# A change to a kernel

A Trainium2 kernel in raw Bass. Each change is traced through the code before it is run; then its result is given, and at the end why.

## The inputs

From the reference program:

~~~python
kernel_name = 'mk_recurrent_d1_jaxref_r8_88a42d'
~~~

The reference program's inputs, by name, type and shape:

~~~text
L0_attn_hidden_states: float32 [8, 512, 256]
L0_attn_Wq: float32 [256, 32, 64]
L0_attn_bq: float32 [32, 64]
L0_attn_Wk: float32 [256, 8, 64]
L0_attn_bk: float32 [8, 64]
L0_attn_Wv: float32 [256, 8, 64]
L0_attn_bv: float32 [8, 64]
L0_attn_Wo: float32 [32, 64, 256]
L0_attn_bo: float32 [256]
L0_attn_sinks: float32 [32]
L0_ffn_weight: float32 [256, 256]
L0_ffn_weight_scale: float32 []
L0_ffn_bias: float32 [256]
~~~

## The kernel

This version passes the check below. Parts that the changes do not touch are left out, as marked.

~~~python
from contextlib import ExitStack
import numpy as np
import concourse.bass as bass
import concourse.mybir as mybir
F32 = mybir.dt.float32
F32R = mybir.dt.float32r
BF16 = mybir.dt.bfloat16
U32 = mybir.dt.uint32
ALU = mybir.AluOpType
ACT = mybir.ActivationFunctionType
AX = mybir.AxisListType
P = 128
BATCH, SEQ, M = 8, 512, 256
HEADS, KV, D = 32, 8, 64
GROUP = HEADS // KV
TILES = SEQ // P
KT = M // P
HALF = D // 2
QUAD = P // HALF
QUADS = KV // QUAD
STEPS = BATCH * KV
NR = GROUP
DV = D + 1
V_SLOTS = KV + 1
W_K, W_V, W_Q = 0, QUADS * 2 * P, QUADS * 2 * P + KV * D
W_ALL = W_Q + KV * 2 * P
WINDOW = 128
WAVELENGTH = 150000.0
SCALE = D ** -0.25
LN_EPS = 1e-5
FP8_MAX, SCALE_EPS = 448.0, 1e-7
MASKED = -1e30
LOWEST = -3e38
EXPONENT_BITS = 0x7F800000
FP8_MIN_NORMAL = 2.0 ** -6
ROUND_TO_4_BITS = 1.5 * 2.0 ** 20
NP = 6
SIGMOID_LOWEST = -87.0
W_CHUNKS, O_CHUNKS = 3 * KT, 4
N_CHUNKS = W_CHUNKS + O_CHUNKS + 1
FFN_CHUNK = W_CHUNKS + 1
ROWS = (BATCH - 1) * TILES
CHUNK_ORDER = (0, 1, 2, 3, 6, 4, 7, 5, 8, 9, 10)
Q_IN = 16 * 2
K_HIGH_IN = 16 * 4
K_LOW_IN = 16 * 2
BLOCKS = [[k for k in (t - 1, t + 1, t) if 0 <= k < TILES] for t in range(TILES)]
FIRST = [sum(len(b) for b in BLOCKS[:t]) for t in range(TILES + 1)]
CUT = [sum(len(b) - 1 for b in BLOCKS[:t]) for t in range(TILES + 1)]
NB, NCUT = FIRST[-1], CUT[-1]
def upto(eng, sem, count):
    if count > 0:
        eng.wait_ge(sem, count)
def stand_apart(eng, passed):
    eng.sem_inc(passed, 1)
def back(step, q, n):
    return (step, q - n) if q >= n else (step - 1, q - n + TILES)
def high_count(n):
    return CHUNK_ORDER.index(n) + 1
def low_count(n):
    return CHUNK_ORDER.index(n) - KT + 1
def real(step):
    return 0 <= step < STEPS
def window(q):
    k0 = max(q - 1, 0)
    return k0, (min(q + 1, TILES - 1) - k0 + 1) * P
def chunk_at(n, k, q):
    if (k, q) in ((1, 2), (1, 3)):
        return ("k", 2 * n + 1, q - 2) if 0 <= n < BATCH else None
    if (k, q) in ((5, 3), (6, 1)):
        return ("k", 2 * n + 2, k - 5) if 0 <= n and n + 1 < BATCH else None
    if k == KV - 1 and q >= 1:
        return ("v", n + 1, q - 1) if n + 1 < BATCH else None
    if (k, q) == (0, 1):
        return ("v", n, TILES - 1) if 0 <= n < BATCH else None
    if n == 0 and (k, q) in ((4, 1), (4, 2)):
        return ("xq", 0, q - 1)
    if (k, q) == (0, 2):
        return ("xq", n, 1) if 1 <= n < BATCH else None
    if (k, q) == (5, 2):
        return ("x", n + 1, 1) if n + 1 < BATCH else None
    return None
def ffn_at(n, k, q):
    slots = ((5, 0), (6, 0)) if n == 0 else ((1, 0), (1, 2))
    return slots.index((k, q)) if 0 <= n < BATCH and (k, q) in slots else None
def heads_at(it, q):
    return (0, 2, 1, 3) if it >= 0 and q == 0 or it >= 0 and chunk_at(it // KV, it % KV, q) is not None else (0, 1, 2, 3)
def gated_window_attention(nc, x, w_all, b_q, b_k, b_v, w_o, b_o, sinks, w_ffn, w_scale, b_ffn, rope_cos, rope_sin,
# ... lines 89 to 92 left out
    with ExitStack() as ctx:
        def sb(name, shape, dt):
            return ctx.enter_context(nc.sbuf_tensor(name, shape, dt))
# ... lines 96 to 101 left out
        q_bias = sb("q_bias", [P, 2 * KV], F32)
# ... lines 103 to 106 left out
        cos = sb("cos", [P, SEQ], F32)
        sin = sb("sin", [P, SEQ], F32)
# ... lines 109 to 135 left out
        q_even = sb("q_even", [P, SEQ], F32)
        ident_raw = q_even[:, 0:P]
        q_odd = sb("q_odd", [P, SEQ], F32)
        q_first = sb("q_first", [P, SEQ], F32)
        q_second = sb("q_second", [P, SEQ], F32)
        q_first_hi = sb("q_first_hi", [P, SEQ], F32)
        q_second_hi = sb("q_second_hi", [P, SEQ], F32)
# ... lines 143 to 163 left out
        def bank(name):
            return ctx.enter_context(nc.psum_tensor(name, [P, 512], F32))
        ring = [bank(f"ring{i}") for i in range(3)]
        score = [bank(f"score{i}") for i in range(2)]
# ... lines 168 to 170 left out
        def sem(name):
            return ctx.enter_context(nc.semaphore(name))
        s_const_in = sem("const_in")
        s_turn_in = sem("turn_in")
# ... lines 175 to 218 left out
        s_q_pe = sem("q_pe")
        s_even_done = sem("even_done")
        s_odd_done = sem("odd_done")
        s_rope = sem("rope")
# ... lines 223 to 259 left out
        turns = [(k_bias[:, :], b_k), (cos[:, :], rope_cos), (sin[:, :], rope_sin), (q_bias[:, :], b_q)]
# ... lines 261 to 273 left out
        def raw(n):
            return spare[chunk_at_first[n]]
        def first_x(m):
            return spare[x_at_first[m - 1]].rearrange("p (t m) -> p t m", m=M)
        @block.sync
        def _(sp):
            def load_first_x(m):
                sp.dma_start(first_x(m), x_rows[m]).then_inc(first_x_in[m - 1], 16)
            def load_chunk(n):
                sp.dma_start(raw(n), chunks[n][0]).then_inc(chunk_in[n], 16)
            def keys_high_in(t):
                quad, r = t // QUAD, slice(t % QUAD, P, QUAD)
                sp.wait_ge(s_k_hi, 2 * quad + 2)
                upto(sp, s_score_pe, NB * (t - 2))
                upto(sp, s_kT_high_in, K_HIGH_IN * t)
                for row, part in ((0, k_first_hi), (HALF, k_second_hi), (D, k_first_hi), (D + HALF, k_second_hi)):
                    sp.dma_start(kT_high[row:row + HALF, t % 3, :].bitcast(F32), part[r, :]).then_inc(s_kT_high_in, 16)
            def keys_low_in(t):
                quad, r = t // QUAD, slice(t % QUAD, P, QUAD)
                sp.wait_ge(s_k_lo, 2 * quad + 2)
                upto(sp, s_score_pe, NB * (t - 2))
                upto(sp, s_kT_low_in, K_LOW_IN * t)
                for row, part in ((0, k_first), (HALF, k_second)):
                    sp.dma_start(kT_low[row:row + HALF, t % 3, :].bitcast(F32), part[r, :]).then_inc(s_kT_low_in, 16)
            def queries_in(a, second):
                row, low, high, ready, done = (HALF, q_second, q_second_hi, s_second_lo, s_qT_second_in) if second else \
                    (0, q_first, q_first_hi, s_first_lo, s_qT_first_in)
                upto(sp, s_score_pe, NB * (a - 1))
                sp.wait_ge(ready, a + 1)
                upto(sp, done, Q_IN * a)
                sp.dma_start(qT_full[row:row + HALF, a % 2, :, :].bitcast(F32), low[:, :]).then_inc(done, 16)
                sp.dma_start(qT_full[D + row:D + row + HALF, a % 2, :, :].bitcast(F32), high[:, :]).then_inc(done, 16)
            def highs_in(b):
                sp.wait_ge(s_qT_first_in, Q_IN * (b + 1))
                sp.wait_ge(s_qT_second_in, Q_IN * (b + 1))
                upto(sp, s_qT_high_in, 16 * b)
                sp.dma_start(qT_high[0:D, b % 2, :, :].bitcast(F32), qT_full[D:2 * D, b % 2, :, :].bitcast(F32)) \
                    .then_inc(s_qT_high_in, 16)
            def result(n, j):
                sp.wait_ge(s_fin_done, n * 2 + j + 1)
                sp.dma_start(out_t[n][:, 2 * j:2 * j + 2, :], x_res[:, 2 * j:2 * j + 2, :]).then_inc(s_out_put, 16)
# ... lines 315 to 370 left out
            for dst, src in turns:
                sp.dma_start(dst, src).then_inc(s_turn_in, 16)
            load_first_x(1)
            for dst, src in consts:
                sp.dma_start(dst, src).then_inc(s_const_in, 16)
            sp.wait_ge(s_w_lo_done, 1)
            load_first_x(2)
# ... lines 378 to 392 left out
            sp.wait_ge(s_out_put, 32 * BATCH)
        @block.gpsimd
        def _(pool):
            nc.gpsimd.memset(ident_raw, 0.0).then_inc(s_id_memset, 1)
            nc.gpsimd.memset(mask[:, :], 0.0).then_inc(s_id_memset, 1)
            nc.gpsimd.memset(eps_all[:, :], LN_EPS).then_inc(s_id_memset, 1)
            nc.gpsimd.memset(minus_half_all[:, :], -0.5).then_inc(s_id_memset, 1)
            nc.gpsimd.memset(v[:, :, :, :], 1.0).then_inc(s_id_memset, 1)
            pool.wait_ge(s_id_memset, 5)
            nc.gpsimd.affine_select(out=ident_raw, in_=ident_raw, compare_op=ALU.not_equal, fill=1.0, base=0,
                                    pattern=[[-1, P]], channel_multiplier=1).then_inc(s_id_ready, 1)
            nc.gpsimd.affine_select(out=mask[:, 0:P], in_=mask[:, 0:P], compare_op=ALU.is_ge, fill=MASKED, base=0,
                                    pattern=[[1, P]], channel_multiplier=-1).then_inc(s_id_ready, 1)
            nc.gpsimd.affine_select(out=mask[:, 2 * P:], in_=mask[:, 2 * P:], compare_op=ALU.is_ge, fill=MASKED,
                                    base=0, pattern=[[-1, P]], channel_multiplier=1).then_inc(s_id_ready, 1)
            def rstd_of(i):
                pool.wait_ge(s_ln_stat, i + 1)
                nc.gpsimd.tensor_tensor(rstd[:, :], moments[:, :, 1], eps_all[:, 0:TILES], ALU.add).then_inc(s_ln_eps, 1)
                pool.wait_ge(s_ln_eps, i + 1)
                nc.gpsimd.tensor_tensor(rstd[:, :], rstd[:, :], minus_half_all[:, 0:TILES], ALU.pow).then_inc(s_ln_rstd, 1)
            def rows_rstd(first, last):
                pool.wait_ge(s_row_stat, last)
                i = slice((first - 1) * TILES, last * TILES)
                nc.gpsimd.tensor_tensor(x_rstd[:, i], x_moments[:, i, 1], eps_all[:, i], ALU.add).then_inc(s_row_eps, 1)
                pool.wait_ge(s_row_eps, 2 if first > 1 else 1)
                nc.gpsimd.tensor_tensor(x_rstd[:, i], x_rstd[:, i], minus_half_all[:, i], ALU.pow) \
                    .then_inc(s_row_rstd, 1)
            def chunk_low(n):
                pool.wait_ge(s_w_hi_done, high_count(n))
                _, hi, lo = chunks[n]
                nc.gpsimd.tensor_tensor(lo, raw(n), hi.bitcast(F32), ALU.subtract).then_inc(s_late_lo_done, 1)
            def turn_even(a):
                pool.wait_ge(s_even_done, a)
                upto(pool, s_qT_first_in, Q_IN * a)
                upto(pool, s_qT_second_in, Q_IN * a)
                nc.gpsimd.tensor_tensor(q_first[:, :], q_even[:, :], cos[:, :], ALU.mult).then_inc(s_rope, 1)
                nc.gpsimd.tensor_tensor(q_second[:, :], q_even[:, :], sin[:, :], ALU.mult).then_inc(s_rope, 1)
            def turn_odd(a):
                pool.wait_ge(s_odd_done, a)
                nc.gpsimd.tensor_tensor(q_second_hi[:, :], q_odd[:, :], sin[:, :], ALU.mult).then_inc(s_rope, 1)
                pool.wait_ge(s_rope, 6 * a + 3)
                nc.gpsimd.tensor_tensor(q_first[:, :], q_first[:, :], q_second_hi[:, :], ALU.subtract) \
                    .then_inc(s_rope, 1)
            def turn_rest(a):
                nc.gpsimd.tensor_tensor(q_odd[:, :], q_odd[:, :], cos[:, :], ALU.mult).then_inc(s_rope, 1)
                pool.wait_ge(s_rope, 6 * a + 5)
                nc.gpsimd.tensor_tensor(q_second[:, :], q_second[:, :], q_odd[:, :], ALU.add).then_inc(s_rope, 1)
            def first_sums():
                pool.wait_ge(s_rope, 3)
                nc.gpsimd.tensor_tensor(q_first[:, :], q_first[:, :], q_second_hi[:, :], ALU.subtract) \
                    .then_inc(s_rope, 1)
                pool.wait_ge(s_rope, 5)
                nc.gpsimd.tensor_tensor(q_second[:, :], q_second[:, :], q_odd[:, :], ALU.add).then_inc(s_rope, 1)
            def first_low(a):
                pool.wait_ge(s_first_hi, a + 1)
                nc.gpsimd.tensor_tensor(q_first[:, :], q_first[:, :], q_first_hi[:, :], ALU.subtract) \
                    .then_inc(s_first_lo, 1)
            def second_low(a):
                pool.wait_ge(s_second_hi, a + 1)
                nc.gpsimd.tensor_tensor(q_second[:, :], q_second[:, :], q_second_hi[:, :], ALU.subtract) \
                    .then_inc(s_second_lo, 1)
            def keys_sum(quad):
                pool.wait_ge(s_k_turned, 4 * quad + 4)
                nc.gpsimd.tensor_tensor(k_first[:, :], k_first[:, :], k_first_hi[:, :], ALU.subtract) \
                    .then_inc(s_k_summed, 1)
                nc.gpsimd.tensor_tensor(k_second[:, :], k_second[:, :], k_second_hi[:, :], ALU.add) \
                    .then_inc(s_k_summed, 1)
            def keys_low(quad):
                pool.wait_ge(s_k_hi, 2 * quad + 2)
                nc.gpsimd.tensor_tensor(k_first[:, :], k_first[:, :], k_first_hi[:, :], ALU.subtract) \
                    .then_inc(s_k_lo, 1)
                nc.gpsimd.tensor_tensor(k_second[:, :], k_second[:, :], k_second_hi[:, :], ALU.subtract) \
                    .then_inc(s_k_lo, 1)
            def finish(n, j):
                pool.wait_ge(s_gated, n * 2 + j + 1)
                pool.wait_ge(s_res_got, 16 * n + 16)
                nc.gpsimd.tensor_tensor(x_res[:, 2 * j:2 * j + 2, :], x_res[:, 2 * j:2 * j + 2, :],
                                        gate[:, 2 * j:2 * j + 2, :], ALU.add).then_inc(s_fin_done, 1)
            def cut(c, q):
                for n, k in enumerate(BLOCKS[q]):
                    if k == q:
                        continue
                    pool.wait_ge(s_exp_done, NB * c + FIRST[q] + n + 1)
                    sign = 1 if k > q else -1
                    pr = prob[:, q % 2 * 3 + n, :].rearrange("p (h n) -> p h n", h=GROUP)
                    stand_apart(pool, s_pool_passed)
                    nc.gpsimd.affine_select(out=pr, in_=pr, compare_op=ALU.is_ge, fill=0.0, base=0,
                                            pattern=[[0, GROUP], [sign, P]], channel_multiplier=-sign) \
                        .then_inc(s_cut_done, 1)
            def step(it):
# ... lines 483 to 486 left out
                for q in range(TILES):
# ... lines 488 to 495 left out
                    if q == 1 and real(a):
                        turn_even(a)
                        turn_odd(a)
                    if (k, q) in ((2, 0), (6, 2)) and new_keys:
                        keys_sum(quad)
                    if (k, q) == (2, 0) and new_keys:
                        keys_low(quad)
                    if q == 2 and real(a):
                        first_low(a)
                        turn_rest(a)
                    if q == 3 and real(a):
                        second_low(a)
# ... lines 508 to 513 left out
                        chunk_low(FFN_CHUNK)
                    if it == 0 and q == 3:
                        chunk_low(5)
                    if it == 1 and q == 0:
                        rows_rstd(1, 4)
                    if it == 1 and q == 3:
                        chunk_low(8)
                    if it == 3 and q == 0:
                        chunk_low(9)
                    if it == 3 and q == 3:
                        chunk_low(10)
            rstd_of(0)
            chunk_low(2)
            chunk_low(3)
            keys_sum(0)
            first_sums()
            first_low(0)
            second_low(0)
            keys_low(0)
            chunk_low(6)
            turn_even(1)
            turn_odd(1)
            turn_rest(1)
            first_low(1)
            second_low(1)
            for it in range(STEPS + 1):
                step(it)
        @block.scalar
        def _(act):
            def chunk_high(n):
                act.wait_ge(chunk_in[n], 16)
                if n == FFN_CHUNK:
                    act.wait_ge(s_const_in, 16 * len(consts))
                    nc.scalar.activation(raw(n), raw(n), ACT.Copy, scale=scale_w[:, 0:1]).then_inc(s_w_scaled, 1)
                    act.wait_ge(s_w_scaled, 1)
                nc.scalar.activation(chunks[n][1], raw(n), ACT.Copy).then_inc(s_w_hi_done, 1)
            act.wait_ge(s_id_ready, 3)
            nc.scalar.activation(ident_b[:, :], ident_raw, ACT.Copy).then_inc(s_id_ready, 1)
            nc.scalar.activation(ident_r[:, :], ident_raw, ACT.Copy).then_inc(s_id_ready, 1)
            def x_high(m, k):
                act.wait_ge(s_xT_pe, m * KT + k + 1)
                nc.scalar.activation(xT_hi[:, k, :], ring[2 - k][:, :], ACT.Copy).then_inc(s_xT_hi_done, 1)
            def xq_turned(m, k):
                act.wait_ge(s_xqT_pe, m * KT + k + 1)
                nc.scalar.activation(xqT[:, k, :], ring[2 - k if m else 1][:, :], ACT.Copy).then_inc(s_xqT_done, 1)
            def scale_x(m):
                act.wait_ge(s_inv_ready, 1)
                act.wait_ge(s_xn_done, m + 1)
                act.wait_ge(s_xT_pe, m * KT + KT)
                nc.scalar.activation(x_in[:, :, :], x_in[:, :, :], ACT.Copy, scale=inv_scale[:, 0:1]) \
                    .then_inc(s_x_scaled, 1)
            def ffn_exp(n, j):
                act.wait_ge(s_ffn_clamped, n * 2 + j + 1)
                e = ffn_e if n else ffn_e_first
                nc.scalar.activation(e[:, :, :], e[:, :, :], ACT.Exp, scale=-1.0) \
                    .then_inc(s_ffn_exp, 1)
            def exps(c, q, n):
                act.wait_ge(s_score_pe, NB * c + FIRST[q] + n + 1)
                nc.scalar.activation(prob[:, q % 2 * 3 + n, :], score[(FIRST[q] + n) % 2][:, :], ACT.Exp) \
                    .then_inc(s_exp_done, 1)
            def even_out(a):
                act.wait_ge(s_q_pe, 2 * a + 1)
                act.wait_ge(s_rope, 6 * (a - 1) + 2)
                nc.scalar.activation(q_even[:, :], ring[1][:, :], ACT.Identity,
                                     bias=q_bias[:, a % KV * 2:a % KV * 2 + 1]).then_inc(s_even_done, 1)
            def odd_out(a):
                act.wait_ge(s_q_pe, 2 * a + 2)
                upto(act, s_rope, 6 * a)
                nc.scalar.activation(q_odd[:, :], ring[1][:, :], ACT.Identity,
                                     bias=q_bias[:, a % KV * 2 + 1:a % KV * 2 + 2]).then_inc(s_odd_done, 1)
            def first_high(a):
                act.wait_ge(s_rope, 6 * a + (4 if a else 5))
                nc.scalar.activation(q_first_hi[:, :].bitcast(F32R), q_first[:, :], ACT.Copy).then_inc(s_first_hi, 1)
            def second_high(a):
                act.wait_ge(s_rope, 6 * a + 6)
                nc.scalar.activation(q_second_hi[:, :].bitcast(F32R), q_second[:, :], ACT.Copy) \
                    .then_inc(s_second_hi, 1)
            def keys_first_high(quad):
                act.wait_ge(s_k_summed, 2 * quad + 2)
                nc.scalar.activation(k_first_hi[:, :].bitcast(F32R), k_first[:, :], ACT.Copy).then_inc(s_k_hi, 1)
            def keys_second_high(quad):
                nc.scalar.activation(k_second_hi[:, :].bitcast(F32R), k_second[:, :], ACT.Copy).then_inc(s_k_hi, 1)
            def max_rows(s, pair):
                act.wait_ge(s_max_turned_pe, 2 * s + pair + 1)
                for h in range(GROUP):
                    last = nc.scalar.activation(qT_high[D:D + NR, s % 2, h, pair * 2 * P:(pair + 1) * 2 * P],
                                                ring[2][0:NR, 0:2 * P], ACT.Copy, scale=ident[0:NR, h:h + 1])
                last.then_inc(s_max_rows_done, 1)
            def sinks_out(s, pair):
                act.wait_ge(s_neg_done, 2 * s + pair + 1)
                for h in range(GROUP):
                    col = s % KV * GROUP + h
                    last = nc.scalar.activation(sink_exp[:, s % 2, 2 * pair:2 * pair + 2, h],
                                                neg_parts[:, pair, :, h].bitcast(F32), ACT.Exp,
                                                bias=sink[:, col:col + 1])
                last.then_inc(s_sink_done, 1)
            def negated(s, pair):
                act.wait_ge(s_max_done, TILES * GROUP * s + 2 * GROUP * (pair + 1))
                upto(act, s_max_turned_pe, 2 * s + pair - 1)
                nc.scalar.activation(neg_parts[:, pair, :, :], row_max[:, pair, :, :], ACT.Copy, scale=-1.0) \
                    .then_inc(s_neg_done, 1)
            def o_high(c, q):
                act.wait_ge(s_oT_pe, TILES * c + q + 1)
                nc.scalar.activation(oT_hi[:, q % 2, :], ring[2][:, 0:KT * P], ACT.Copy).then_inc(s_oT_hi_done, 1)
            def step(it):
                n, k = it // KV, it % KV
                a, b = it + 2, it + 1
                quad = 2 * n + 1 + k // 4
                for q in range(TILES):
                    other = chunk_at(n, k, q)
                    if it == 0 and q == 0:
                        act.wait_ge(s_late_lo_done, low_count(6))
                        act.wait_ge(s_row_done, 2)
                    if q == 0 and real(a):
                        even_out(a)
                    if real(it):
                        exps(it, q, 0)
                        exps(it, q, 1)
                    if q == 0 and real(a):
                        odd_out(a)
                    if q == 1 and real(it):
                        max_rows(it, 1)
# ... lines 636 to 642 left out
                    if other is not None and other[0] == "xq":
                        if n:
                            xq_turned(n, 0)
                        xq_turned(n, other[2])
                    if real(it) and len(BLOCKS[q]) > 2:
                        exps(it, q, 2)
                    if q == 1 and real(it):
# ... lines 650 to 676 left out
                        chunk_high(10)
                    if it == 3 and q == 1:
                        scale_x(0)
                    if it in (5, 6) and q == (1 if it == 5 else 3):
                        ffn_exp(0, it - 5)
                    if (k, q) in ((2, 2), (4, 2)) and 1 <= n < BATCH:
                        ffn_exp(n, k // 2 - 1)
                    if (k, q) == (6, 0) and 1 <= n + 1 < BATCH:
                        scale_x(n + 1)
            chunk_high(0)
            chunk_high(1)
            chunk_high(2)
            for k in range(KT):
                x_high(0, k)
            chunk_high(3)
            keys_first_high(0)
            keys_second_high(0)
            first_high(0)
            second_high(0)
            for it in range(-1, STEPS + 1):
                step(it)
        @block.vector
        def _(dve):
            def statistics(buf, tiles):
                for t in tiles:
                    nc.vector.bn_stats(stats[:, t, :], buf[:, t, :]).then_inc(s_ln_bn, 1)
            def moments_of(i):
                upto(dve, s_xn_done, i)
                for t in range(TILES):
                    dve.wait_ge(s_ln_bn, TILES * i + t + 1)
                    stand_apart(dve, s_dve_passed)
                    last = nc.vector.bn_aggr(moments[:, t, :], stats[:, t, :])
                last.then_inc(s_ln_stat, 1)
            def normalise(i, buf, tiles):
                dve.wait_ge(s_ln_rstd, i + 1)
                for t in tiles:
                    last = nc.vector.tensor_scalar(buf[:, t, :], buf[:, t, :], moments[:, t, 0:1], rstd[:, t:t + 1],
                                                   ALU.subtract, ALU.mult)
                if TILES - 1 in tiles:
                    last.then_inc(s_xn_done, 1)
            def survey_spread(m):
                buf, i = first_x(m), (m - 1) * TILES
                dve.wait_ge(first_x_in[m - 1], 16)
                if m == 1:
                    dve.wait_ge(s_ln_stat, 1)
                else:
                    dve.wait_ge(s_row_stat, m - 1)
                for t in range(TILES):
                    nc.vector.bn_stats(stats[:, t, :], buf[:, t, :]).then_inc(s_row_bn, 1)
                for t in range(TILES):
                    dve.wait_ge(s_row_bn, i + t + 1)
                    stand_apart(dve, s_dve_passed)
                    last = nc.vector.bn_aggr(x_moments[:, i + t, :], stats[:, t, :])
                last.then_inc(s_row_stat, 1)
            def survey_max(m):
                i = (m - 1) * TILES
                nc.vector.tensor_reduce(x_ends[:, i:i + TILES], first_x(m), AX.X, ALU.max)
            def survey_min(m):
                i = ROWS + (m - 1) * TILES
                nc.vector.tensor_reduce(x_ends[:, i:i + TILES], first_x(m), AX.X, ALU.min).then_inc(s_row_done, 1)
            def widest_first():
                nc.vector.tensor_reduce(x_ends[:, 2 * ROWS:], x_in[:, :, :], AX.XY, ALU.max,
                                        apply_absolute_value=True).then_inc(s_row_self, 1)
            def widest():
                dve.wait_ge(s_row_rstd, 2)
                dve.wait_ge(s_row_done, BATCH - 1)
                ends = x_ends[:, 0:2 * ROWS].rearrange("p (a i) -> p a i", a=2)
                mean = x_moments[:, :, 0:1].rearrange("p i a -> p a i").broadcast_to([P, 2, ROWS])
                rstds = x_rstd[:, :].rearrange("p (a i) -> p a i", a=1).broadcast_to([P, 2, ROWS])
                nc.vector.tensor_tensor(ends, ends, mean, ALU.subtract).then_inc(s_row_self, 1)
                dve.wait_ge(s_row_self, 2)
                nc.vector.tensor_tensor(ends, ends, rstds, ALU.mult).then_inc(s_row_self, 1)
                dve.wait_ge(s_row_self, 3)
                nc.vector.tensor_reduce(amax[:, :], x_ends[:, :], AX.X, ALU.max, apply_absolute_value=True) \
                    .then_inc(s_amax_done, 1)
            def chunk_low(n):
                dve.wait_ge(s_w_hi_done, high_count(n))
                _, hi, lo = chunks[n]
                nc.vector.tensor_tensor(lo, raw(n), hi.bitcast(F32), ALU.subtract).then_inc(s_w_lo_done, 1)
            def exponents(m, j):
                dve.wait_ge(s_x_scaled, m + 1)
                if j:
                    dve.wait_ge(s_xq_done, 2 * m + 1)
                val, big = x_in[:, 2 * j:2 * j + 2, :], ffn_e[:, :, :]
                nc.vector.tensor_scalar(big.bitcast(U32), val.bitcast(U32), EXPONENT_BITS, None,
                                        ALU.bitwise_and).then_inc(s_quant_self, 1)
                dve.wait_ge(s_quant_self, 6 * m + 3 * j + 1)
                nc.vector.tensor_scalar(big, big, FP8_MIN_NORMAL, ROUND_TO_4_BITS, ALU.max, ALU.mult) \
                    .then_inc(s_quant_self, 1)
            def quantise(m, j):
                val, big = x_in[:, 2 * j:2 * j + 2, :], ffn_e[:, :, :]
                dve.wait_ge(s_quant_self, 6 * m + 3 * j + 2)
                nc.vector.tensor_tensor(val, val, big, ALU.add).then_inc(s_quant_self, 1)
            def quantised(m, j):
                val, big = x_in[:, 2 * j:2 * j + 2, :], ffn_e[:, :, :]
                dve.wait_ge(s_quant_self, 6 * m + 3 * j + 3)
                upto(dve, s_xqT_pe, KT * m)
                nc.vector.tensor_tensor(xq[:, 2 * j:2 * j + 2, :], val, big, ALU.subtract).then_inc(s_xq_done, 1)
            def x_low(m, k):
                dve.wait_ge(s_xT_hi_done, KT * m + k + 1)
                nc.vector.tensor_tensor(xT_lo[:, k, :], ring[2 - k][:, :], xT_hi[:, k, :].bitcast(F32),
                                        ALU.subtract).then_inc(s_xT_lo_done, 1)
            def ffn_bias_on(n, j):
                upto(dve, s_fin_done, (n - 1) * 2 + j + 1)
                dve.wait_ge(s_ffn_pe, n * 2 + j + 1)
                nc.vector.tensor_tensor(gate[:, 2 * j:2 * j + 2, :],
                                        ring[2][:, :].rearrange("p (t m) -> p t m", t=2),
                                        ffn_bias[:, :].rearrange("p (a m) -> p a m", a=1)
                                        .broadcast_to([P, 2, M]), ALU.add).then_inc(s_ffn_z, 1)
            def ffn_clamp(n, j):
                dve.wait_ge(s_ffn_z, n * 2 + (2 if n else j + 1))
                dve.wait_ge(s_xq_done, n * 2 + 2)
                upto(dve, s_gate_done, n * 2 + j)
                e = ffn_e if n else ffn_e_first
                nc.vector.tensor_scalar(e[:, :, :], gate[:, 2 * j:2 * j + 2, :], SIGMOID_LOWEST, None,
                                        ALU.max).then_inc(s_ffn_clamped, 1)
            def ffn_one_more(n, j):
                dve.wait_ge(s_ffn_exp, n * 2 + j + 1)
                e = ffn_e if n else ffn_e_first
                nc.vector.tensor_scalar(e[:, :, :], e[:, :, :], 1.0, None, ALU.add).then_inc(s_ffn_sum, 1)
            def ffn_invert(n, j, part):
                if part == 0:
                    dve.wait_ge(s_ffn_sum, n * 2 + j + 1)
                e = (ffn_e if n else ffn_e_first)[:, part // 2, part % 2 * P:(part % 2 + 1) * P]
                nc.vector.reciprocal(e, e).then_inc(s_ffn_inverse, 1)
            def ffn_gate(n, j):
                dve.wait_ge(s_ffn_inverse, n * 8 + j * 4 + 4)
                pair = gate[:, 2 * j:2 * j + 2, :]
                e = ffn_e if n else ffn_e_first
                nc.vector.tensor_tensor(pair, pair, e[:, :, :], ALU.mult).then_inc(s_gate_done, 1)
            def gated(n, j):
                if j == 0:
# ... lines 809 to 814 left out
                nc.vector.tensor_tensor(sums, acc[j][:, :].rearrange("p (t m) -> p t m", t=2),
                                        out_bias[:, :].rearrange("p (a m) -> p a m", a=1).broadcast_to([P, 2, M]),
                                        ALU.add).then_inc(s_fin_read, 1)
                dve.wait_ge(s_fin_read, n * 2 + j + 1)
                nc.vector.tensor_tensor(pair, sums, pair, ALU.mult).then_inc(s_gated, 1)
            def keys_turn(quad, odd):
                dve.wait_ge(s_k_pe, 2 * quad + odd + 1)
                bank = ring[0] if quad == 0 and odd else ring[1]
                b = k_bias[:, quad % QUADS * 2 + odd:quad % QUADS * 2 + odd + 1]
                if odd:
                    parts = ((k_first_hi, sin), (k_second_hi, cos))
                else:
                    upto(dve, s_kT_high_in, K_HIGH_IN * QUAD * quad)
                    upto(dve, s_kT_low_in, K_LOW_IN * QUAD * quad)
                    parts = ((k_first, cos), (k_second, sin))
                for dst, turn in parts:
                    nc.vector.scalar_tensor_tensor(dst[:, :], bank[:, :], b, turn[:, :], ALU.add, ALU.mult) \
                        .then_inc(s_k_turned, 1)
            def first_queries_turn(odd):
                dve.wait_ge(s_q_pe, odd + 1)
                parts = ((q_second_hi, sin), (q_odd, cos)) if odd else ((q_first, cos), (q_second, sin))
                for dst, turn in parts:
                    nc.vector.scalar_tensor_tensor(dst[:, :], score[odd][:, :], q_bias[:, odd:odd + 1], turn[:, :],
                                                   ALU.add, ALU.mult).then_inc(s_rope, 1)
            def values(m, t):
                dve.wait_ge(s_v_pe, TILES * m + t + 1)
                bank = (pv_bank, acc[0], ring[2], ring[1])[t] if m == 0 else ring[1]
                last = KV - 1 + m % 2
                nc.vector.tensor_tensor(v[:, 0:KV - 1, t, 0:D],
                                        bank[:, 0:(KV - 1) * D].rearrange("p (g d) -> p g d", d=D),
                                        v_bias[:, 0:(KV - 1) * D].rearrange("p (g d) -> p g d", d=D), ALU.add)
                nc.vector.tensor_tensor(v[:, last, t, 0:D], bank[:, (KV - 1) * D:], v_bias[:, (KV - 1) * D:],
                                        ALU.add).then_inc(s_v_done, 1)
            def maximum(b, q, h, order):
                dve.wait_ge(s_max_pe, TILES * GROUP * b + GROUP * q + order.index(h) + 1)
                if q % 2 == 0 and h == 0:
                    upto(dve, s_neg_done, 2 * b + q // 2 - 2 + 1)
                k0, cols = window(q)
                m0 = (k0 - q + 1) * P
                stand_apart(dve, s_dve_passed)
                col = b % KV * GROUP + h
                nc.vector.tensor_tensor_reduce(junk[:, h % 2, 0:cols], ring[h % 2][:, 0:cols], mask[:, m0:m0 + cols],
                                               1.0, sink[:, col:col + 1], ALU.add, ALU.max,
                                               row_max[:, q // 2, q % 2, h:h + 1]).then_inc(s_max_done, 1)
            def normalised(c, q):
                i = TILES * c + q
                dve.wait_ge(s_sink_done, 2 * c + q // 2 + 1)
                dve.wait_ge(s_pv_pe, i + 1)
                nc.vector.tensor_tensor(den[:, :], pv[:, :, D], sink_exp[:, c % 2, q, :], ALU.add) \
                    .then_inc(s_norm_self, 1)
                dve.wait_ge(s_norm_self, 2 * i + 1)
                nc.vector.reciprocal(rden[:, :], den[:, :]).then_inc(s_norm_self, 1)
                dve.wait_ge(s_norm_self, 2 * i + 2)
                upto(dve, s_oT_pe, i)
                nc.vector.tensor_tensor(o_norm[:, :, :], pv[:, :, 0:D],
                                        rden[:, :].rearrange("p (h a) -> p h a", a=1).broadcast_to([P, GROUP, D]),
                                        ALU.mult).then_inc(s_norm_done, 1)
            def o_low(c, q):
                dve.wait_ge(s_oT_hi_done, TILES * c + q + 1)
                nc.vector.tensor_tensor(oT_lo[:, q % 2, :], ring[2][:, 0:KT * P], oT_hi[:, q % 2, :].bitcast(F32),
                                        ALU.subtract).then_inc(s_oT_lo_done, 1)
            def largest():
                dve.wait_ge(s_amax_pe, 1)
                nc.vector.tensor_reduce(scale_row[:, 0:1], ring[2][0:1, 0:P], AX.X, ALU.max).then_inc(s_amax_self, 1)
                dve.wait_ge(s_amax_self, 1)
                nc.vector.tensor_scalar(scale_row[:, 1:2], scale_row[:, 0:1], 1.0 / FP8_MAX, SCALE_EPS, ALU.mult,
                                        ALU.max).then_inc(s_amax_self, 1)
                dve.wait_ge(s_amax_self, 2)
                nc.vector.reciprocal(scale_row[:, 2:3], scale_row[:, 1:2]).then_inc(s_amax_self, 1)
            def scale_out():
                dve.wait_ge(s_scale_pe, 1)
                nc.vector.tensor_copy(inv_scale[:, :], ring[2][:, 0:1]).then_inc(s_inv_ready, 1)
            def beside(it, n, k, q):
                m = n + 1
# ... lines 889 to 1033 left out
                        maximum(r, tile, 3, order)
                    if real(back(it, q, 1)[0]):
                        normalised(*back(it, q, 1))
            nc.vector.memset(kT_low[D:D + 32, :, :].bitcast(F32), 1.0).then_inc(s_ones_ready, 1)
            dve.wait_ge(s_x_got, 16)
            statistics(x_in, range(TILES))
            moments_of(0)
            normalise(0, x_in, range(TILES))
            chunk_low(0)
            chunk_low(1)
            x_low(0, 0)
            x_low(0, 1)
            dve.wait_ge(s_turn_in, 16 * len(turns))
            keys_turn(0, 0)
            keys_turn(0, 1)
            first_queries_turn(0)
            first_queries_turn(1)
            survey_spread(1)
            survey_max(1)
            survey_min(1)
            dve.wait_ge(s_const_in, 16 * len(consts))
            for t in range(TILES - 1):
                values(0, t)
            for m in range(2, 3):
                survey_spread(m)
                survey_max(m)
                survey_min(m)
            for it in range(-1, STEPS + 1):
                step(it)
        @block.tensor
        def _(pe):
            def turn_x(m, k):
                for t in range(TILES):
                    last = nc.tensor.transpose(ring[2 - k][:, t * P:(t + 1) * P], x_in[:, t, k * P:(k + 1) * P],
                                               ident[:, :])
                last.then_inc(s_xT_pe, 1)
            def turn_xq(m, k):
                for t in range(TILES):
                    last = nc.tensor.matmul(ring[2 - k if m else 1][:, t * P:(t + 1) * P], xq[:, t, k * P:(k + 1) * P],
                                            ident_b[:, :], start=True, stop=True)
                last.then_inc(s_xqT_pe, 1)
            def ffn(n, j):
                pe.wait_ge(s_xqT_done, n * KT + KT)
                if n == 0:
                    pe.wait_ge(s_late_lo_done, low_count(FFN_CHUNK))
                for t in range(2):
                    tile = 2 * j + t
                    for k in range(KT):
                        for part in (ffn_hi, ffn_lo):
                            last = nc.tensor.matmul(ring[2][:, t * M:(t + 1) * M], xqT[:, k, tile * P:(tile + 1) * P],
                                                    part[:, k * M:(k + 1) * M], start=(k == 0 and part is ffn_hi),
                                                    stop=(k == KT - 1 and part is ffn_lo))
                last.then_inc(s_ffn_pe, 1)
            def project(col, done, bank):
                products = [(w, xs, k) for k in range(KT)
                            for w, xs in ((w_hi, xT_hi), (w_lo, xT_hi), (w_hi, xT_lo))]
                for n, (w, xs, k) in enumerate(products):
                    last = nc.tensor.matmul(bank[:, :], w[:, k, col:col + P], xs[:, k, :], start=(n == 0),
                                            stop=(n == len(products) - 1))
                last.then_inc(done, 1)
            def project_values(t, bank):
                products = [(xs, w, k) for k in range(KT)
                            for xs, w in ((xT_hi, w_hi), (xT_hi, w_lo), (xT_lo, w_hi))]
                for n, (xs, w, k) in enumerate(products):
                    last = nc.tensor.matmul(bank[:, :], xs[:, k, t * P:(t + 1) * P], w[:, k, W_V:W_V + KV * D],
                                            start=(n == 0), stop=(n == len(products) - 1))
                last.then_inc(s_v_pe, 1)
            def turn_over(count):
                for _ in range(count):
                    nc.tensor.matmul(acc[1][:, :], ident_r[:, :], xT_hi[:, 0, :], start=True, stop=True)
            def warm(count):
                for _ in range(count):
                    nc.tensor.matmul(acc[1][:, 0:P], ident_r[:, :], ident_r[:, :], start=True, stop=True)
            def queries(a, odd):
                if a == 0:
                    pe.wait_ge(s_late_lo_done, low_count(3))
                elif odd:
                    pe.wait_ge(s_even_done, a)
                else:
                    upto(pe, s_max_done, TILES * GROUP * (a - 1) - GROUP)
                    if a == 1:
                        pe.wait_ge(s_k_turned, 2)
                    if a == 4:
                        pe.wait_ge(s_late_lo_done, low_count(5))
                project(W_Q + (a % KV * 2 + odd) * P, s_q_pe, ring[1] if a else score[odd])
            def turn_max(s, pair):
                pe.wait_ge(s_neg_done, 2 * s + pair + 1)
                upto(pe, s_max_rows_done, 2 * s + pair)
                if s == 0 and pair == 0:
                    pe.wait_ge(s_v_done, TILES - 1)
                for t in range(2):
                    last = nc.tensor.matmul(ring[2][0:NR, t * P:(t + 1) * P], neg_parts[:, pair, t, :], ident_r[:, :],
                                            start=True, stop=True)
                last.then_inc(s_max_turned_pe, 1)
            def score_rows(b, q, h, it, slot, order):
                if q == 0 and h == 0:
                    pe.wait_ge(s_qT_first_in, Q_IN * (b + 1))
                    pe.wait_ge(s_qT_second_in, Q_IN * (b + 1))
                    pe.wait_ge(s_kT_high_in, K_HIGH_IN * (b + 1))
                    if b == 0:
                        pe.wait_ge(s_k_turned, 4)
                if h == 1 and b == 0 and q == 0:
                    pe.wait_ge(s_odd_done, 1)
                elif h == 1:
                    other = chunk_at(it // KV, it % KV, slot) if it >= 0 else None
                    if slot == 0 and real(it + 2):
                        pe.wait_ge(s_odd_done, it + 2)
                    elif other is not None:
                        ring1_read(other)
                done = TILES * GROUP * b + GROUP * q
                if h == 0:
                    upto(pe, s_max_done, done - GROUP + heads_at(*back(it, slot, 1)).index(2) + 1)
                elif h == 1:
                    upto(pe, s_max_done, done)
                else:
                    pe.wait_ge(s_max_done, done + order.index(h - 2) + 1)
                k0, cols = window(q)
                nc.tensor.matmul(ring[h % 2][:, 0:cols], qT_full[:, b % 2, h, q * P:(q + 1) * P],
                                 kT_high[:, b % 3, k0 * P:k0 * P + cols], start=True, stop=True).then_inc(s_max_pe, 1)
            def ring1_read(other):
                kind, i, j = other
                if kind == "k":
                    pe.wait_ge(s_k_turned, 4 * i + 2 * j + 2)
                elif kind == "v":
                    pe.wait_ge(s_v_done, TILES * i + j + 1)
                elif kind == "x":
                    pe.wait_ge(s_xT_lo_done, KT * i + KT)
                else:
                    pe.wait_ge(s_xqT_done, KT * i + j + 1)
            def scores(c, q, n):
                k, blk = BLOCKS[q][n], FIRST[q] + n
                if n == 0 and q == 0:
                    pe.wait_ge(s_qT_high_in, 16 * (c + 1))
                    pe.wait_ge(s_kT_low_in, K_LOW_IN * (c + 1))
                if c == 0 and q == 0 and n < 2:
                    pe.wait_ge(s_rope, 5)
                if n == 0 and q % 2 == 0:
                    pe.wait_ge(s_max_rows_done, 2 * c + q // 2 + 1)
                upto(pe, s_exp_done, NB * c + blk - 1)
                nc.tensor.matmul(score[blk % 2][:, :], kT_high[:, c % 3, k * P:(k + 1) * P],
                                 qT_full[:, c % 2, :, q * P:(q + 1) * P], start=True, stop=False)
                nc.tensor.matmul(score[blk % 2][:, :], kT_low[0:D + NR, c % 3, k * P:(k + 1) * P],
                                 qT_high[0:D + NR, c % 2, :, q * P:(q + 1) * P], start=False, stop=True) \
                    .then_inc(s_score_pe, 1)
            def weigh(c, q, h):
                if h == 0:
                    if c % KV == 0:
                        pe.wait_ge(s_v_done, TILES * (c // KV) + min(q + 2, TILES))
                    pe.wait_ge(s_exp_done, NB * c + FIRST[q + 1])
                    pe.wait_ge(s_cut_done, NCUT * c + CUT[q + 1])
                    upto(pe, s_norm_done, TILES * c + q)
                slot = c % KV if c % KV < KV - 1 else KV - 1 + c // KV % 2
                for n, k in enumerate(BLOCKS[q]):
                    last = nc.tensor.matmul(pv[:, h, :], prob[:, q % 2 * 3 + n, h * P:(h + 1) * P],
                                            v[:, slot, k, :], start=(n == 0), stop=(n == len(BLOCKS[q]) - 1))
                if h == GROUP - 1:
                    last.then_inc(s_pv_pe, 1)
            def turn_o(c, q):
                pe.wait_ge(s_norm_done, TILES * c + q + 1)
                upto(pe, s_oT_lo_done, TILES * c + q)
                o_flat = o_norm[:, :, :].rearrange("p h d -> p (h d)")
                for k in range(KT):
                    last = nc.tensor.transpose(ring[2][:, k * P:(k + 1) * P], o_flat[:, k * P:(k + 1) * P],
                                               ident[:, :])
                last.then_inc(s_oT_pe, 1)
            def out_project(c, q):
# ... lines 1200 to 1202 left out
                if fresh:
                    upto(pe, s_fin_read, (c // KV - 1) * 2 + q // 2 + 1)
                pe.wait_ge(s_oT_lo_done, TILES * c + q + 1)
                for k in range(KT):
# ... lines 1207 to 1213 left out
            def largest():
                pe.wait_ge(s_amax_done, 1)
                nc.tensor.transpose(ring[2][0:1, 0:P], amax[:, :], ident[:, :]).then_inc(s_amax_pe, 1)
            def scale_over():
                pe.wait_ge(s_amax_self, 3)
                nc.tensor.matmul(ring[2][:, 0:1], ones, scale_row[:, 2:3], start=True, stop=True) \
                    .then_inc(s_scale_pe, 1)
            def other_chunk(other, b, q):
                kind, i, j = other
                upto(pe, s_max_done, TILES * GROUP * b + GROUP * q)
                if kind == "k":
                    project(W_K + (i % QUADS * 2 + j) * P, s_k_pe, ring[1])
                elif kind == "v":
                    project_values(j, ring[1])
                elif kind == "x":
                    turn_x(i, 1)
                else:
                    turn_xq(i, j)
# ... lines 1232 to 1238 left out
                    def ring2_free():
                        if real(c3[0]):
                            pe.wait_ge(s_oT_lo_done, TILES * c3[0] + c3[1] + 1)
                    def row(h):
                        if real(r):
                            score_rows(r, tile, h, it, q, heads_at(it, q))
                            if it < 0:
                                turn_over(1)
                    def weighed(h):
                        if real(c1[0]):
                            weigh(*c1, h)
                    def maxima_turn():
                        if q == 1 and real(it):
                            ring2_free()
                            turn_max(it, 1)
                        if q == 3 and real(b):
                            ring2_free()
                            turn_max(b, 0)
# ... lines 1257 to 1291 left out
                    def third():
                        if real(it) and len(BLOCKS[q]) > 2:
                            scores(it, q, 2)
# ... lines 1295 to 1360 left out
def kernel(L0_attn_hidden_states, L0_attn_Wq, L0_attn_bq, L0_attn_Wk, L0_attn_bk, L0_attn_Wv, L0_attn_bv, L0_attn_Wo,
# ... lines 1362 to 1364 left out
    def host(a):
        return np.asarray(a)
# ... lines 1367 to 1377 left out
    cos = np.repeat((np.cos(freqs) * np.float32(SCALE)).T, QUAD, axis=0)
    sin = np.repeat((np.sin(freqs) * np.float32(SCALE)).T, QUAD, axis=0)
# ... lines 1380 to 1385 left out
    args = [nc.dram_tensor(n, a.shape, mybir.dt.from_np(a.dtype), kind="ExternalInput").ap()
            for n, a in arrays.items()]
    out = nc.dram_tensor("out", (BATCH, SEQ, M), F32, kind="ExternalOutput").ap()
# ... lines 1389 to 1392 left out
~~~

## The check

Each version is built for the chip and then run in the instruction-level simulator with its race detector on. The run must end, and the outputs must be finite and agree with the reference within bounds. A version can fail by a data race, a semaphore race, a deadlock, NaN or inf, wrong values, a read of memory that it has not written, or a refusal by the build. The simulator fills memory that was never written with NaN and refuses most reads of bytes that still belong to an earlier tile.

## Change 1, to the kernel above

~~~diff
--- before.py
+++ after.py
@@ -422,13 +422,13 @@
                 _, hi, lo = chunks[n]
                 nc.gpsimd.tensor_tensor(lo, raw(n), hi.bitcast(F32), ALU.subtract).then_inc(s_late_lo_done, 1)
             def turn_even(a):
-                pool.wait_ge(s_even_done, a)
+                pool.wait_ge(s_even_done, a + 1)
                 upto(pool, s_qT_first_in, Q_IN * a)
                 upto(pool, s_qT_second_in, Q_IN * a)
                 nc.gpsimd.tensor_tensor(q_first[:, :], q_even[:, :], cos[:, :], ALU.mult).then_inc(s_rope, 1)
                 nc.gpsimd.tensor_tensor(q_second[:, :], q_even[:, :], sin[:, :], ALU.mult).then_inc(s_rope, 1)
             def turn_odd(a):
-                pool.wait_ge(s_odd_done, a)
+                pool.wait_ge(s_odd_done, a + 1)
                 nc.gpsimd.tensor_tensor(q_second_hi[:, :], q_odd[:, :], sin[:, :], ALU.mult).then_inc(s_rope, 1)
                 pool.wait_ge(s_rope, 6 * a + 3)
                 nc.gpsimd.tensor_tensor(q_first[:, :], q_first[:, :], q_second_hi[:, :], ALU.subtract) \
@@ -436,12 +436,6 @@
             def turn_rest(a):
                 nc.gpsimd.tensor_tensor(q_odd[:, :], q_odd[:, :], cos[:, :], ALU.mult).then_inc(s_rope, 1)
                 pool.wait_ge(s_rope, 6 * a + 5)
-                nc.gpsimd.tensor_tensor(q_second[:, :], q_second[:, :], q_odd[:, :], ALU.add).then_inc(s_rope, 1)
-            def first_sums():
-                pool.wait_ge(s_rope, 3)
-                nc.gpsimd.tensor_tensor(q_first[:, :], q_first[:, :], q_second_hi[:, :], ALU.subtract) \
-                    .then_inc(s_rope, 1)
-                pool.wait_ge(s_rope, 5)
                 nc.gpsimd.tensor_tensor(q_second[:, :], q_second[:, :], q_odd[:, :], ALU.add).then_inc(s_rope, 1)
             def first_low(a):
                 pool.wait_ge(s_first_hi, a + 1)
@@ -526,7 +520,9 @@
             chunk_low(2)
             chunk_low(3)
             keys_sum(0)
-            first_sums()
+            turn_even(0)
+            turn_odd(0)
+            turn_rest(0)
             first_low(0)
             second_low(0)
             keys_low(0)
@@ -573,16 +569,16 @@
                     .then_inc(s_exp_done, 1)
             def even_out(a):
                 act.wait_ge(s_q_pe, 2 * a + 1)
-                act.wait_ge(s_rope, 6 * (a - 1) + 2)
-                nc.scalar.activation(q_even[:, :], ring[1][:, :], ACT.Identity,
+                upto(act, s_rope, 6 * (a - 1) + 2)
+                nc.scalar.activation(q_even[:, :], (ring[1] if a else score[0])[:, :], ACT.Identity,
                                      bias=q_bias[:, a % KV * 2:a % KV * 2 + 1]).then_inc(s_even_done, 1)
             def odd_out(a):
                 act.wait_ge(s_q_pe, 2 * a + 2)
                 upto(act, s_rope, 6 * a)
-                nc.scalar.activation(q_odd[:, :], ring[1][:, :], ACT.Identity,
+                nc.scalar.activation(q_odd[:, :], (ring[1] if a else score[1])[:, :], ACT.Identity,
                                      bias=q_bias[:, a % KV * 2 + 1:a % KV * 2 + 2]).then_inc(s_odd_done, 1)
             def first_high(a):
-                act.wait_ge(s_rope, 6 * a + (4 if a else 5))
+                act.wait_ge(s_rope, 6 * a + 4)
                 nc.scalar.activation(q_first_hi[:, :].bitcast(F32R), q_first[:, :], ACT.Copy).then_inc(s_first_hi, 1)
             def second_high(a):
                 act.wait_ge(s_rope, 6 * a + 6)
@@ -689,6 +685,8 @@
             for k in range(KT):
                 x_high(0, k)
             chunk_high(3)
+            even_out(0)
+            odd_out(0)
             keys_first_high(0)
             keys_second_high(0)
             first_high(0)
@@ -830,12 +828,6 @@
                 for dst, turn in parts:
                     nc.vector.scalar_tensor_tensor(dst[:, :], bank[:, :], b, turn[:, :], ALU.add, ALU.mult) \
                         .then_inc(s_k_turned, 1)
-            def first_queries_turn(odd):
-                dve.wait_ge(s_q_pe, odd + 1)
-                parts = ((q_second_hi, sin), (q_odd, cos)) if odd else ((q_first, cos), (q_second, sin))
-                for dst, turn in parts:
-                    nc.vector.scalar_tensor_tensor(dst[:, :], score[odd][:, :], q_bias[:, odd:odd + 1], turn[:, :],
-                                                   ALU.add, ALU.mult).then_inc(s_rope, 1)
             def values(m, t):
                 dve.wait_ge(s_v_pe, TILES * m + t + 1)
                 bank = (pv_bank, acc[0], ring[2], ring[1])[t] if m == 0 else ring[1]
@@ -1046,8 +1038,6 @@
             dve.wait_ge(s_turn_in, 16 * len(turns))
             keys_turn(0, 0)
             keys_turn(0, 1)
-            first_queries_turn(0)
-            first_queries_turn(1)
             survey_spread(1)
             survey_max(1)
             survey_min(1)
@@ -1108,7 +1098,7 @@
                 if a == 0:
                     pe.wait_ge(s_late_lo_done, low_count(3))
                 elif odd:
-                    pe.wait_ge(s_even_done, a)
+                    pe.wait_ge(s_even_done, a + 1)
                 else:
                     upto(pe, s_max_done, TILES * GROUP * (a - 1) - GROUP)
                     if a == 1:
@@ -1133,11 +1123,11 @@
                     if b == 0:
                         pe.wait_ge(s_k_turned, 4)
                 if h == 1 and b == 0 and q == 0:
-                    pe.wait_ge(s_odd_done, 1)
+                    pe.wait_ge(s_odd_done, 2)
                 elif h == 1:
                     other = chunk_at(it // KV, it % KV, slot) if it >= 0 else None
                     if slot == 0 and real(it + 2):
-                        pe.wait_ge(s_odd_done, it + 2)
+                        pe.wait_ge(s_odd_done, it + 3)
                     elif other is not None:
                         ring1_read(other)
                 done = TILES * GROUP * b + GROUP * q
@@ -1166,7 +1156,7 @@
                     pe.wait_ge(s_qT_high_in, 16 * (c + 1))
                     pe.wait_ge(s_kT_low_in, K_LOW_IN * (c + 1))
                 if c == 0 and q == 0 and n < 2:
-                    pe.wait_ge(s_rope, 5)
+                    pe.wait_ge(s_odd_done, 1)
                 if n == 0 and q % 2 == 0:
                     pe.wait_ge(s_max_rows_done, 2 * c + q // 2 + 1)
                 upto(pe, s_exp_done, NB * c + blk - 1)
~~~

### Trace

1. Hunks in order.
- Pool `turn_even`/`turn_odd`: waits on `s_even_done`/`s_odd_done` go from `a` to `a + 1`.
- Pool `first_sums` is removed. The prologue calls `turn_even(0)`, `turn_odd(0)`, `turn_rest(0)` (q_even, q_odd, q_first, q_second, q_second_hi, cos, sin, `s_rope`).
- ACT `even_out`/`odd_out`: source is `score[0]`/`score[1]` for a = 0. The rope wait in `even_out` becomes `upto`.
- ACT `first_high`: threshold 4 for a = 0 instead of 5.
- ACT prologue: `even_out(0)`, `odd_out(0)` after `chunk_high(3)` (q_bias, q_even, q_odd, score banks).
- DVE: `first_queries_turn` and its two calls are removed.
- PE `queries`: `s_even_done` goes to `a + 1`. `score_rows`: `s_odd_done` goes to 2 and `it + 3`. `scores`: `s_rope` 5 becomes `s_odd_done` 1.

2. Counts of `s_even_done` and `s_odd_done`. ACT now increments each once for a = 0, so `even_out(a)` brings the count to a + 1.
- First trip: `turn_even(0)` waits for 1, produced by `even_out(0)`. `turn_even(1)` waits for 2, from step(-1).
- Middle: at it = 10, a = 12, `odd_out(12)` makes 13 and `score_rows` waits `it + 3` = 13.
- Last: at it = 61, a = 63, count and wait are both 64. At it = 62, `real(it + 2)` is false and nothing waits.
- For b = 0 (it = -1) the wait is 2, which matches `odd_out(1)`.
Counts agree.

3. Count of `s_rope`. For a = 0 `turn_even` gives 1, 2 and `turn_odd` gives 3. Its wait `6 * a + 3` = 3 passes and the subtract gives 4. `turn_rest` gives 5, waits for 5, and gives 6. `first_high(0)` at 4 sees the finished q_first. `second_high(0)` at 6 sees q_second. `even_out(1)` waits for 2 and `odd_out(1)` for 6. The total per step stays 6. Every increment is now made by Pool alone, so no wait has two kinds of producer.

4. Does the new prologue order deadlock? ACT reaches `even_out(0)` after `chunk_high(3)`, needing `s_q_pe` 1. PE `queries(0, 0)` waits `s_late_lo_done` 2 (`low_count(3)` = 3 - 2 + 1), given by Pool `chunk_low(2)` and `chunk_low(3)`, which need `chunk_high(3)` already issued by ACT. `queries(0, 1)` has no `s_even_done` wait, because `a == 0` takes the first branch. Pool `keys_sum(0)` needs DVE's four `s_k_turned`, and DVE needs no ACT work newly placed behind `even_out(0)`. Then Pool waits for `s_even_done` 1 and `s_odd_done` 1, both issued before ACT waits on `s_k_summed` or `s_first_hi`-related work. No cycle appears in the printed lines. The PE prologue is left out.

5. Do `cos` and `sin` reach Pool safely? The removed DVE block stood behind `dve.wait_ge(s_turn_in, 16 * len(turns))`, and Pool has no such wait. However, `keys_sum(0)` precedes `turn_even(0)` and does `pool.wait_ge(s_k_turned, 4)`. DVE makes those increments only in `keys_turn(0, 0)` and `keys_turn(0, 1)`, after its wait for `s_turn_in` 64. The two tables are ordered by that chain.

6. q_even overlaps `ident_raw = q_even[:, 0:P]`. `even_out(0)` writes it. Pool's writes are behind `act.wait_ge(s_id_ready, 3)`. ACT's two identity reads precede it on the same queue. They also feed `s_id_ready`, which the transposes behind `s_xT_pe` presumably use; that wait is left out. q_even and q_odd have no DVE writer now.

7. Score banks. PE writes score[0] and score[1] for the first queries, and ACT reads them after `s_q_pe` 1 and 2. PE next writes score[0] in `scores(0, 0, 0)`, after `s_odd_done` 1. The odd activation is issued behind the even one on ACT's FIFO, so both bank reads are covered before that write. No DVE access to these banks remains in the prologue.

8. `q_bias` is the remaining operand. It is written by `sp.dma_start(dst, src).then_inc(s_turn_in, 16)`, the last entry of `turns`. The new reader is ACT: `bias=q_bias[:, 0:1]` in `even_out(0)`. Which wait covers it? Its own waits are `s_q_pe` 1 and `upto(act, s_rope, -4)`, which issues nothing. Earlier on ACT stand waits on `chunk_in[0..3]`, `s_id_ready` and `s_xT_pe`. None counts `s_turn_in`.

9. Could the order come transitively through `s_q_pe`? PE `queries(0, 0)` waits only on `s_late_lo_done` 2. Pool's increments there stand behind `rstd_of(0)` and `s_w_hi_done`, which come from `s_ln_stat` and ACT's chunk work. `s_ln_stat` comes from `moments_of(0)`, ahead of DVE's `s_turn_in` wait. The projections also need DVE's `x_low(0, 0)` and `x_low(0, 1)`, again ahead of that wait. The first semaphore carrying `s_turn_in` is `s_k_turned`. PE's printed waits on it are in `queries(1, 0)` and `score_rows` at b = 0, both later than `queries(0, 0)`. The keys go to ring[1] and ring[0] and the queries to score[0] and score[1], so no bank reuse calls for an earlier wait. The PE prologue itself is left out, yet the later explicit waits for 2 and 4 suggest that none stands before.

10. Could `chunk_in[3]` imply that q_bias landed, by queue order? The Trainium skill says that DMAs through the same engine or queue are not ordered in completion, and only the full semaphore count shows that data has landed. So issue order on SP does not help here.

11. In the old version ACT first used q_bias in `even_out(1)`, after `act.wait_ge(s_rope, 2)`. Those two increments were DVE's, made behind `s_turn_in` 64. The change removes that chain for a = 0. At a = 1 the chain exists again, through `s_k_turned` and Pool's rope increments. `odd_out(0)` reads `q_bias[:, 1:2]` with the same gap.

12. Weighing. Counts, rope thresholds, banks, cos and sin all close. The unordered pair is the DMA write of `q_bias` against ACT's reads in `even_out(0)` and `odd_out(0)`. It does not depend on the data. If the transfer were very late the read would meet unwritten bytes, but with loads issued early the likelier first report is the race itself. The forecast is a data race on q_bias.

Verdict before the run: it fails with a data race (chance of passing: 8 in 100).

### Result

The version failed with a data race.

~~~text
RaceCondition: Single-core race (core 0)
READ(q_bias) without proper synchronization with prior op WRITE(q_bias) that updates turn_in to 64, but this READ only waited on turn_in >= 0. The prior op is SDMA packets on HWDGE queue of SP (qSPDynamicHW) engines 0,1,2,3,4,5,6,7,8,9,10,11,12,13,14,15 (#8 on engine 0).
Prior Instruction I-60 :  SP DMACopy out=[dt.float32@q_bias_set:[[16, 128], [1, 16]]] in=[dt.float32@in_b_q_set:[[16, 128], [1, 16]]] queue=qSPDynamicHW mode=Copy oob_is_err=True cce_op=AluOpType.bypass single_packet=False ant_dge_precooked=True  update:S[turn_in]+=16
Current Instruction I-4214 : ACT Activation wait:S[q_pe]>=1 out=[dt.float32@q_even_set:[[512, 128], [1, 512]]] in=[dt.float32@score0_set:[[512, 128], [1, 512]], dt.float32@q_bias_set:[[16, 128], [1, 1]], 1, 0] func=ActivationFunctionType.Identity  update:S[even_done]++1
~~~

## Trying a fix

Steps 8 to 11 already found this: the load of `q_bias`, I-60, brings `turn_in` to 64, while ACT's I-4214 in `even_out(0)` waits only for `q_pe` 1 and so has `turn_in` >= 0. `odd_out(0)` has the same gap. ACT needs `turn_in` 64 before both reads; one wait ahead of `even_out(0)` covers them.

~~~diff
--- before.py
+++ after.py
@@ -686,4 +686,5 @@
                 x_high(0, k)
             chunk_high(3)
+            act.wait_ge(s_turn_in, 16 * len(turns))
             even_out(0)
             odd_out(0)
~~~

The full count of four loads, 64, shows that `q_bias` has landed, and ACT's later reads in `odd_out(0)` and the steps stand behind the same wait. `sp` issues `turns` before its wait for `s_w_lo_done`, and DVE already needs the same count, so a new deadlock is unlikely. No count changes. What remains is a second race hidden by the first, likely in left-out lines that relied on DVE's removed waits. Chance of passing: 87 in 100.

The patched version passed the check.

The pass confirms that the wait closes the reported race and that no second fault shows in the simulator; the patched version was not run on a chip. The patch cures the fault and keeps the whole change. The four loads share one semaphore, so ACT waits for all of them; its key work behind that already needed DVE's same wait through `s_k_summed`. The forecast's mention of left-out lines was a guess, and no second race appeared.

## Why change 1 failed

The deciding rule comes from the Trainium skill's page on DMA: a transfer's data has landed only once its full semaphore count has arrived, and queue order does not replace the wait. Before the change DVE's wait protected the first queries' bias, and ACT's `even_out(1)` stood behind DVE's two `s_rope` increments. A chip has the same hazard: a late transfer gives ACT stale bias bytes, though a load issued early may often land in time.

The trace in hindsight. The forecast was right, by the reported pair. Step 8 decided it; steps 9 and 10 ruled out the transitive and queue-order ways, and step 11 named what protected the old kernel. Recounted: -4, 64, `low_count(3)` = 2, and 13 at it = 10 all hold. One list in step 9 is incomplete: `ring1_read` also has PE wait on `s_k_turned`, but only for later quads, so the conclusion stands.

Steps 4 and 9 lean on the PE prologue, which is left out. The failing run settles step 9's doubt, since the checker found no path from the loads to the read. The pass of the patched version settles step 4's, since that run ended without a deadlock. Step 6 left the wait of the identity's readers open; the same pass shows no race or deadlock there in the simulator.

To carry over. When a computation moves to another engine, list every DMA-loaded operand it reads, small biases included, and find on the new engine a wait or a chain that carries each load's full semaphore count.
